# A change to a kernel

A Trainium2 kernel in raw Bass. Each change is traced through the code before it is run; then its result is given, and at the end why.

## The inputs

The reference program's inputs, by name, type and shape:

~~~text
x: float32 [3125, 128]
src: int32 [53125]
dst: int32 [53125]
edge_attr_128: float32 [53125, 128]
edge_type_32: int32 [53125]
edge_weight1: float32 [53125, 1]
L0_gnn_weight: float32 [8, 128, 128]
L0_gnn_w_comp: float32 [32, 8]
L0_gnn_bias_param: float32 [128]
L1_gnn_eps: float32 [1]
L1_gnn_W1: float32 [128, 256]
L1_gnn_b1: float32 [256]
L1_gnn_gamma: float32 [256]
L1_gnn_beta: float32 [256]
L1_gnn_W2: float32 [256, 128]
L1_gnn_b2: float32 [128]
~~~

## The kernel

This version passes the check below. Parts that the changes do not touch are left out, as marked.

~~~python
from contextlib import ExitStack
import concourse.bass as bass
from concourse import mybir
F32 = mybir.dt.float32
F16 = mybir.dt.float16
BF16 = mybir.dt.bfloat16
I32 = mybir.dt.int32
ALU = mybir.AluOpType
ACT = mybir.ActivationFunctionType
AX_X = mybir.AxisListType.X
# ... lines 11 to 20 stand in the diff
LN_EPS = 1e-5
BN_EPS = 1e-5
def gnn_resnorm_kernel(nc, x, src, dst, edge_attr, etype, norm, weight, w_comp, bias0,
                       eps, w1, b1, gamma, beta, w2, b2, out):
    N, F = x.shape
    E = src.shape[0]
    B = weight.shape[0]
    R = w_comp.shape[0]
# ... lines 29 to 34 stand in the diff
    GROUPS = T // GROUP
    NP = N + WIN - 1
    WIDE = 125
# ... lines 38 to 43 left out
    PQ = 13
    PIECES = TQ // PQ
    assert TQ % PQ == 0 and PIECES == 8 and GROUP <= PQ and PQ * 4 * B <= 512 and PQ >= GROUP
    HIGHS = -(-N // P)
    KEYS = HIGHS * WIN
    FAR = 4096.0
    PAIRS = GROUPS // PAIR
# ... lines 51 to 56 stand in the diff
    relations = nc.dram_tensor("relations", (4, TQ, P), F16, kind="Internal").ap()
    adjacency = nc.dram_tensor("adjacency", (P, PAIRS, HIGHS * SPREAD), F16, kind="Internal").ap()
    x1_table = nc.dram_tensor("x1_table", (N, F), F32, kind="Internal").ap()
    with ExitStack() as ctx:
        def sb(name, shape, dt=F32):
            return ctx.enter_context(nc.sbuf_tensor(name, shape, dt))
        def sem(name):
            return ctx.enter_context(nc.semaphore(name))
        attrs = sb("attrs", [P, 2 * GROUP, F])
        weighted = sb("weighted", [P, 2, GROUP, B, WIN])
        weighted_flat = weighted[:, :, :, :, :].rearrange("p s t b n -> p (s t b n)")
        rows_a = attrs[0:TQ, :, :].rearrange("p (i q) f -> p i q f", q=4)
# ... lines 69 to 82 stand in the diff
        coef_flat = coef[:, :, :].rearrange("p t b -> p (t b)")
        adj_flat = sb("adj_flat", [P, max(2 * HIGHS * SPREAD, 4 * PQ * P + 2 * T)], F16)
        adj_ring = adj_flat[:, 0:2 * HIGHS * SPREAD].rearrange("p (s n) -> p s n", s=2)
        assert B * WIDE <= B * F
        dst_t = adj_flat[:, 4 * PQ * P:4 * PQ * P + 2 * T].bitcast(F32)
# ... lines 88 to 93 stand in the diff
        comp_diag = sb("comp_diag", [P, 4, B])
        comp_left = sb("comp_left", [P, 4, B])
        comp_parts = sb("comp_parts", [P, 3, 4 * B], BF16)
        ident = sb("ident", [P, P])
        ident16 = sb("ident16", [P, P], F16)
        iota_key = sb("iota_key", [P, KEYS], F16)
# ... lines 100 to 117 left out
        eps_col = sb("eps_col", [P, 1])
# ... lines 119 to 125 stand in the diff
        src_slots = sb("src_slots", [P, RING * GROUP], I32)
        hot = sb("hot", [P, 2, GROUP, WIN])
        wide_hot_sb = weighted_flat[:, B * F + 2 * H:B * F + 2 * H + WIDE]
# ... lines 129 to 150 left out
        ln_std = sb("ln_std", [P, 2, CT])
# ... lines 152 to 166 stand in the diff
        norm_in = sem("norm_in")
# ... lines 168 to 172 left out
        cols_ready = sem("cols_ready")
        rows_ready = sem("rows_ready")
        comp_split = sem("comp_split")
        src_turned = sem("src_turned")
# ... lines 177 to 183 stand in the diff
        relations_out = sem("relations_out")
        etype_in = [sem(f"etype_in{i}") for i in range(4)]
        hot_built = sem("hot_built")
# ... lines 187 to 204 stand in the diff
        parts_step = sem("parts_step")
# ... lines 206 to 210 left out
        wide_slot = [sem(f"wide_slot{r}") for r in range(2)]
# ... lines 212 to 247 left out
        def wait_alone(engine, semaphore, value):
            engine.wait_ge(semaphore, value)
            engine.sem_inc(passed, 1)
        def read_flag(engine, which):
            engine.wait_ge(flag_ready, 1)
            return nc.values_load(wide_flag[0:1, 0:1], engines=(which,), min_val=0, max_val=1,
                                  skip_runtime_bounds_check_because="a comparison's result")
        def chunk_pipeline(engine, *stages, order=None):
            def step(k, s):
                for lag in order or range(len(stages)):
                    stage = stages[lag]
                    if stage is None or isinstance(k, int) and not 0 <= k - lag <= CHUNKS:
                        continue
                    rest = isinstance(k, int) and k - lag == CHUNKS
                    stage(k - lag, (s - lag) % 2, REST if rest else CHUNK)
# ... lines 263 to 277 left out
        attr_tiles = edge_attr[0:(T - 1) * P, :].rearrange("(t p) f -> p t f", p=P)
        last_edges = slice(E - P, E)
        @block.sync
        def _(sp):
# ... lines 282 to 291 stand in the diff
            load_rows(etype_rows, etype, etype_rows_in)
# ... lines 293 to 297 left out
            sp.dma_start(x_table[full:N, F:ROW], ident16[0:N - full, :].bitcast(F32)).then_inc(table_ready, 16)
# ... lines 299 to 303 left out
            with sp.Fori(0, PIECES // 4) as i:
                for s in range(4):
                    wait_alone(sp, hot_built, i * 4 + s + 1)
                    for q in range(4):
                        sp.dma_start(etype_bc[32 * q:32 * q + 32, s, :],
                                     relations[q, bass.ds((i * 4 + s) * PQ, PQ), :].rearrange("t e -> (t e)")
# ... lines 310 to 341 stand in the diff
                    wait_alone(sp, nbr_mm, b + 1)
                    sp.dma_start(adj_blocks[s].rearrange("p g h n -> p (g h n)"),
                                 adjacency[:, bass.ds(b * BLOCK, BLOCK), :].rearrange("p g n -> p (g n)")
                                 ).then_inc(adj_in[s], 16)
                load_block(0, 0)
            with sp.Else():
                def load_attr(t, rows):
                    wait_alone(sp, wide_tile[0], t + 1)
                    sp.dma_start(attrs[:, 0, :], rows).then_inc(wide_attr, 16)
# ... lines 351 to 393 left out
        def _(pool):
            nc.gpsimd.memset(ident[:, :], 0.0).then_inc(const_ready, 1)
# ... lines 396 to 400 left out
            nc.gpsimd.iota(iota_win[:, :], [[1, WIN]], base=0, channel_multiplier=0, **IMPRECISE).then_inc(const_ready, 1)
# ... lines 402 to 408 left out
            pool.wait_ge(const_ready, 10)
# ... lines 410 to 432 stand in the diff
                        pool.wait_ge(x1_out[1], 16 * (CHUNKS // 2 + 1))
                        pool.wait_ge(parts_ready, CHUNKS + 1)
                    with pool.Fori(0, T) as t:
                        wait_alone(pool, wide_slot[r], t + 1)
                        pool.indirect_dma_start(
                            gathered[:, 0, 0:table.shape[1]], None, table[:, :],
                            bass.IndirectOffsetOnAxis(src_slots[:, 0:1], 0)).then_inc(wide_gather[r], 16)
        @block.scalar
        def _(act):
            act.sem_inc(agg_relu, 2)
            act.sem_inc(out_ready, 2 * CT)
            act.sem_inc(x1_t_ready, 2)
            act.sem_inc(hidden_ready, 4)
            act.dma_start(x_table[:, 0:F], x[:, :]).then_inc(table_ready, 16)
            act.wait_ge(comp_zeroed, 1)
            for q in range(4):
# ... lines 449 to 461 stand in the diff
            act.dma_start(bias0_col[:, :], bias0.rearrange("(p a) -> p a", a=1)).then_inc(weights_in, 16)
            act.dma_start(b2_col[:, :], b2.rearrange("(p a) -> p a", a=1)).then_inc(weights_in, 16)
            for col, vec in ((b1_col, b1), (gamma_col, gamma), (beta_col, beta)):
# ... lines 465 to 469 left out
            def load_weights():
                act.dma_start(w_base, weight.rearrange("b i o -> i b o")).then_inc(weights_in, 16)
                act.dma_start(w1_sb, w1[:, :]).then_inc(weights_in, 16)
                act.dma_start(w2_sb, w2.rearrange("(j p) o -> p j o", p=P)).then_inc(weights_in, 16)
            def zero_adjacency(s, j):
# ... lines 475 to 516 stand in the diff
                load_weights()
# ... lines 518 to 529 left out
            def keep_x1(k, s, n):
                act.wait_ge(x1_turned, k + 3)
                nc.scalar.activation(x1_t[:, span(k, n)], psum[:, 4 + s, 0:n], ACT.Copy).then_inc(x1_t_ready, 1)
# ... lines 533 to 559 left out
        @block.tensor
# ... lines 561 to 582 stand in the diff
            turn(rel_rows, 1)
            turn(dstf_rows, 2)
            turn(key_rows, 3).then_inc(turned, 1)
            def coefficient_products(m, s):
                pe.wait_ge(hot_built, m + 5)
                pe.wait_ge(coef_ready, m + 1)
                for j in range(PQ):
                    for part in range(3):
                        last = nc.tensor.matmul(psum[:, 6 + s % 2, j * 4 * B:(j + 1) * 4 * B],
                                                etype_hot[:, s, j * P:(j + 1) * P], comp_parts[:, part, :],
                                                start=(part == 0), stop=(part == 2))
                last.then_inc(coef_mm, 1)
# ... lines 595 to 597 left out
            with pe.Fori(0, PIECES // 4) as i:
                for s in range(4):
                    coefficient_products(i * 4 + s, s)
# ... lines 601 to 641 stand in the diff
                    pe.wait_ge(x1_t_ready, k + 1)
                    for i, rows in tiles_of(REST if k == CHUNKS else CHUNK):
                        for c in range(3):
                            last = nc.tensor.matmul(psum[:, 4 + k % 2, i * P:i * P + rows],
                                                    x1_parts[0:rows, k * CT + i, c, :], ident16[0:rows, 0:rows],
                                                    start=(c == 0), stop=(c == 2))
                    last.then_inc(x1_turned, 1)
            def neighbours():
                def block_sums(i, b, s, first=False):
                    pe.wait_ge(adj_in[s], i * 16 + 16)
                    pe.wait_ge(nbr_added, b * BLOCK + BLOCK + 1)
# ... lines 653 to 655 left out
                    for h in range(HIGHS):
                        if first and h >= (CHUNKS - 2) * CT and h % CT == 0:
                            pe.wait_ge(parts_ready, h // CT + 1)
                        for c in range(3):
                            last = nc.tensor.matmul(psum[:, s, 0:BLOCK * SPREAD], x1_parts[:, h, c, :],
                                                    adj_blocks[s][:, :, h, :], start=(h + c == 0),
                                                    stop=(h == HIGHS - 1 and c == 2))
                    last.then_inc(nbr_mm, 1)
# ... lines 664 to 713 left out
            def turn_x1(k, s, n):
# ... lines 715 to 720 left out
                last.then_inc(x1_turned, 1)
# ... lines 722 to 724 left out
            def into_hidden(k, s, n):
                pe.wait_ge(hidden_ready, k * 2 + 2)
                for j in range(2):
                    last = nc.tensor.matmul(psum[:, 2 * s + j, 0:n], w1_sb[:, j * P:(j + 1) * P],
                                            sums[:, B, span(k, n)], start=True, stop=True)
                last.then_inc(hidden_mm, 1)
# ... lines 731 to 733 left out
            def into_out(k, s, n):
                pe.wait_ge(relu_ready, k * 2 + 2)
                pe.wait_ge(out_t_ready, k + 1)
                for j in range(2):
                    last = nc.tensor.matmul(psum[:, s, 0:n], w2_sb[:, j, :], relu_stage[:, s, j, 0:n],
                                            start=(j == 0), stop=(j == 1))
                last.then_inc(out_mm, 1)
# ... lines 741 to 746 left out
        def _(dve):
            steps = [0]
            def link(instruction):
                steps[0] += 1
                instruction.then_inc(prep, 1)
# ... lines 752 to 759 stand in the diff
            dve.sem_inc(wide_tile[0], 1)
            dve.sem_inc(wide_tile[1], 1)
            dve.sem_inc(x1_ready, 2 * CT)
            dve.sem_inc(res_ready[0], 2)
            dve.sem_inc(out_t_ready, 2)
# ... lines 765 to 768 left out
            link(nc.vector.tensor_scalar(comp_parts[:, 0, :], comp, 1.0, None, ALU.mult))
            link(nc.vector.tensor_tensor(comp_rest, comp, comp_parts[:, 0, :], ALU.subtract))
# ... lines 771 to 791 stand in the diff
                nc.vector.tensor_scalar(etype_hot[:, s, :], etype_bc[:, s, :], relation_col[:, 0:1], None,
                                        ALU.is_equal).then_inc(hot_built, 1)
# ... lines 794 to 812 stand in the diff
                relation_hot(0, s, s)
            dve.wait_ge(relations_out, 16)
# ... lines 815 to 835 stand in the diff
                nc.vector.tensor_copy(dst_t[:, :], psum[:, 2, 0:T])
                dve.wait_ge(const_ready, 13)
                link(nc.vector.tensor_scalar(own_col[:, :], iota_col[:, :], float(P - FRESH), None, ALU.is_ge))
                last_cols = [cols[:, T - 1:T] for cols in (rel_t, key_t, dst_t)]
                for last_col in last_cols:
                    last = nc.vector.tensor_scalar(last_col, last_col, FAR, own_col[:, 0:1], ALU.add, ALU.mult)
                link(last)
                for last_col in last_cols:
                    last = nc.vector.tensor_scalar(last_col, last_col, -FAR, None, ALU.add)
# ... lines 845 to 847 left out
            for s in range(4):
# ... lines 849 to 852 left out
                if s == 1:
                    dve.wait_ge(coef_ready, 4)
                    for g in range(2):
                        places_hot(g, g)
                        weight_hot(g, g)
            for s in range(4):
                coefficients(4 + s, s)
# ... lines 860 to 906 stand in the diff
                    for j in range(BLOCK):
                        window = sums_flat[:, bass.ds(firsts[j] + B * NP, SPREAD)]
                        dve.wait_ge(nbr_added, b * BLOCK + 2 * BLOCK + 1 + j)
                        nc.vector.tensor_tensor(window, psum[:, s, j * SPREAD:(j + 1) * SPREAD], window,
                                                ALU.add).then_inc(nbr_added, 1)
# ... lines 912 to 915 left out
                dve.wait_ge(nbr_added, PAIRS + 2 * BLOCK + 1)
            def edge_round(r):
# ... lines 918 to 922 left out
                with dve.Else():
                    adds = 2 if r == 0 else 1
                    with dve.Fori(0, T) as t:
                        with dve.Fori(0, WIDES) as w:
                            j = t * WIDES + w
                            dve.wait_ge(wide_add[r], j * adds + 1)
                            nc.vector.tensor_scalar(wide_hot_sb[:, :], iota_wide[:, :], wide_starts[:, bass.ds(w, 1)],
                                                    dst_t[:, bass.ds(t, 1)], ALU.add, ALU.is_equal).then_inc(wide_hot[r], 1)
                            if r == 0:
                                dve.wait_ge(wide_hot[r], j + 1)
                                nc.vector.tensor_tensor(
                                    wide_weighted[:, :, :], wide_hot_sb[:, :].unsqueeze(1).to_broadcast([P, B, WIDE]),
                                    coef[:, bass.ds(t, 1), :].rearrange("p t b -> p (t b)").unsqueeze(2)
                                    .to_broadcast([P, B, WIDE]), ALU.mult).then_inc(wide_select, 1)
# ... lines 937 to 1056 left out
~~~

## The check

Each version is built for the chip and then run in the instruction-level simulator with its race detector on. The run must end, and the outputs must be finite and agree with the reference within bounds. A version can fail by a data race, a semaphore race, a deadlock, NaN or inf, wrong values, a read of memory that it has not written, or a refusal by the build. The simulator fills memory that was never written with NaN and refuses most reads of bytes that still belong to an earlier tile.

## Change 1, to the kernel above

~~~diff
--- before.py
+++ after.py
@@ -11,10 +11,13 @@
 AX_XY = mybir.AxisListType.XY
 ENGINE = mybir.EngineType
 P = 128
-WIN = 16
+WIN = 20
 GROUP = 8
+UNIT = 2
 RING = 4
 PAIR = 2
+KEYRING = 4
+SLOTS = 4
 SPREAD = 144
 BLOCK = 2
 CHUNK = 512
@@ -29,6 +32,8 @@
     H = w1.shape[1]
     assert F == P and H == 2 * P and R == 32
     T = -(-E // P)
+    U = T // UNIT
+    GU = GROUP // UNIT
     FRESH = E - (T - 1) * P
     TQ = T // 4
     assert T == 4 * TQ and T % (GROUP * RING) == 0 and 0 < FRESH <= P
@@ -51,6 +56,9 @@
     BLOCKS = PAIRS // BLOCK
     ROW = F + P // 2
     assert PAIR * GROUP * P <= 2048 and KEYS <= 512 and FAR > KEYS and BLOCKS % 2 == 1
+    PU = PAIR * GU
+    RU = RING * GU
+    assert T == U * UNIT and 4 % UNIT == 0
     assert GROUPS == PAIR * PAIRS and PAIRS == BLOCK * BLOCKS and RING == PAIR * BLOCK and BLOCK * SPREAD <= 512
     assert HIGHS * SPREAD % GROUP == 0
     x_table = nc.dram_tensor("x_table", (N, ROW), F32, kind="Internal").ap()
@@ -69,14 +77,14 @@
         rows_b = weighted_flat[0:TQ, :].rearrange("p (i q f) -> p i q f", q=4, f=F)
         src_rows, high_rows, dst_rows = rows_a[:, 0].bitcast(I32), rows_a[:, 1].bitcast(I32), rows_a[:, 2].bitcast(I32)
         srcf_rows, dstf_rows, rel_rows, norm_rows, key_rows = rows_a[:, 3], rows_b[:, 0], rows_b[:, 1], rows_b[:, 2], rows_b[:, 3]
-        base_col = sb("base_col", [TQ, 4])
-        high_col = sb("high_col", [TQ, 4])
-        span_col = sb("span_col", [TQ, 4])
-        src_t = sb("src_t", [P, T])
+        base_col = sb("base_col", [TQ, 2])
+        high_col = sb("high_col", [TQ, 2])
+        src_i = sb("src_i", [P, T], I32)
         rel_t = sb("rel_t", [P, T])
         norm_t = sb("norm_t", [P, T])
         key_t = sb("key_t", [P, T])
-        base_row = sb("base_row", [1, GROUPS, 2 * GROUP], I32)
+        base_row = sb("base_row", [1, GROUPS, 2, GU], I32)
+        extremes = sb("extremes", [1, 8])
         flags = sb("flags", [1, 8])
         wide_flag = sb("wide_flag", [1, 1], I32)
         coef = sb("coef", [P, T, B])
@@ -88,6 +96,8 @@
         etype_bc = adj_flat[:, 0:4 * PQ * P].rearrange("p (s e) -> p s e", s=4)
         etype_rows = coef_flat[0:TQ, 0:4 * P].bitcast(I32).rearrange("p (q e) -> p q e", q=4)
         etype16_rows = coef_flat[0:TQ, 4 * P:6 * P].bitcast(F16).rearrange("p (q e) -> p q e", q=4)
+        high_row, unit_row, step_row = (coef_flat[0:1, (8 + 2 * i) * P:(8 + 2 * i) * P + U] for i in range(3))
+        assert U <= 2 * P
         etype_hot_flat = sb("etype_hot", [P, 2 * PQ * P])
         etype_hot = etype_hot_flat[:, :].bitcast(BF16).rearrange("p (s e) -> p s e", s=4)
         relation_col = sb("relation_col", [P, 1])
@@ -119,7 +129,7 @@
         one_eps = sb("one_eps", [P, 1])
         sums_flat = sb("sums_flat", [P, (B + 1) * NP + SPREAD])
         sums = sums_flat[:, 0:(B + 1) * NP].rearrange("p (b n) -> p b n", n=NP)
-        key_hot = etype_hot_flat[:, 0:GROUP * KEYS].bitcast(F16).rearrange("p (s t n) -> p s t n", s=2, n=KEYS)
+        key_hot = etype_hot_flat[:, 0:KEYRING * UNIT * KEYS // 2].bitcast(F16).rearrange("p (s t n) -> p s t n", t=UNIT, n=KEYS)
         x1_t = etype_hot_flat[:, 0:N]
         gathered = sb("gathered", [P, RING * GROUP, ROW])
         gathered_flat = gathered[:, :, :].rearrange("p t f -> p (t f)")
@@ -152,15 +162,16 @@
         ln_rstd = sb("ln_rstd", [P, 2, CT])
         ln_shift = sb("ln_shift", [P, 2, CT])
         psum = ctx.enter_context(nc.psum_tensor("psum", [P, 8, 512], F32))
-        def tile_psum(slot, i):
-            c = (i % 3) * (B + 1) * WIN
-            return psum[:, 3 * slot + i // 3, c:c + (B + 1) * WIN].rearrange("p (b n) -> p b n", n=WIN)
+        def unit_psum(u):
+            return psum[:, u % SLOTS, 0:(B + 1) * WIN].rearrange("p (b n) -> p b n", n=WIN)
         def wide_psum(b):
             return psum[:, b // 4, (b % 4) * WIDE:(b % 4 + 1) * WIDE]
-        count_stage = norm_t[:, 0:KEYS].bitcast(F16).rearrange("p (s h n) -> p s h n", s=2, n=WIN)
-        assert KEYS <= T
-        def adj_psum(j):
-            return psum[:, 6 + j % 2, 0:KEYS]
+        def adj_psum(u):
+            return psum[:, 4 + u % SLOTS, 0:KEYS]
+        def adj_counts(u):
+            return adj_psum(u).rearrange("p (h n) -> p h n", n=WIN)
+        def pair_counts(p):
+            return adj_ring[:, p % 2, :].rearrange("p (h n) -> p h n", n=SPREAD)
         const_ready = sem("const_ready")
         src_in = sem("src_in")
         rows_in = sem("rows_in")
@@ -177,7 +188,7 @@
         cols_turned = sem("cols_turned")
         turned = sem("turned")
         norm_turned = sem("norm_turned")
-        src_t_ready = sem("src_t_ready")
+        src_i_ready = sem("src_i_ready")
         flag_ready = sem("flag_ready")
         etype_rows_in = sem("etype_rows_in")
         etype16_ready = sem("etype16_ready")
@@ -187,18 +198,17 @@
         coef_mm = sem("coef_mm")
         coef_ready = sem("coef_ready")
         zeroed = sem("zeroed")
-        slots_ready = sem("slots_ready")
-        gather_in = [sem(f"gather_in{i}") for i in range(RING)]
+        gather_in = [sem(f"gather_in{i}") for i in range(RU)]
         attrs_in = [sem(f"attrs_in{i}") for i in range(2)]
         hot_ready = sem("hot_ready")
         select_ready = sem("select_ready")
-        tile_mm = sem("tile_mm")
+        counts_mm = sem("counts_mm")
         sums_mm = sem("sums_mm")
         added = sem("added")
-        key_ready = sem("key_ready")
+        keys_ready = sem("keys_ready")
         adj_zeroed = sem("adj_zeroed")
-        adj_copied = sem("adj_copied")
-        adj_added = sem("adj_added")
+        counts_copied = sem("counts_copied")
+        counts_added = sem("counts_added")
         adj_out = [sem(f"adj_out{i}") for i in range(2)]
         table_ready = sem("table_ready")
         ident_ready = sem("ident_ready")
@@ -282,10 +292,10 @@
             for s in range(2):
                 sp.sem_inc(x1_out[s], 16)
             def load_rows(rows, ap, signal):
-                sp.dma_start(rows[:, 0:3, :],
-                             ap[0:3 * TQ * P].rearrange("(q t e) -> t q e", t=TQ, e=P)).then_inc(signal, 16)
-                sp.dma_start(rows[0:TQ - 1, 3, :],
-                             ap[3 * TQ * P:(T - 1) * P].rearrange("(t e) -> t e", e=P)).then_inc(signal, 16)
+                sp.dma_start(rows[0:TQ - 1, :, :],
+                             ap[0:(T - 4) * P].rearrange("(t q e) -> t q e", q=4, e=P)).then_inc(signal, 16)
+                sp.dma_start(rows[TQ - 1:TQ, 0:3, :],
+                             ap[(T - 4) * P:(T - 1) * P].rearrange("(t q e) -> t q e", q=3, e=P)).then_inc(signal, 16)
                 sp.dma_start(rows[TQ - 1:TQ, 3, :],
                              ap[last_edges].rearrange("(t e) -> t e", e=P)).then_inc(signal, 16)
             load_rows(src_rows, src, src_in)
@@ -310,32 +320,27 @@
                                      .partition_broadcast(32)).then_inc(etype_in[s], 16)
             wide = read_flag(sp, ENGINE.SP)
             with sp.If(wide < 1):
-                def load_attrs(g, s, last, first=False):
-                    if not first:
-                        wait_alone(sp, sums_mm, g - 1)
-                    lo = s % 2 * GROUP
+                def load_attrs(g):
+                    if g >= 2:
+                        sp.wait_ge(sums_mm, (g - 1) * GU)
+                    lo = g % 2 * GROUP
+                    last = g + 1 == GROUPS
                     sp.dma_start(attrs[:, lo:lo + GROUP - 1, :],
-                                 attr_tiles[:, bass.ds(g * GROUP, GROUP - 1), :]).then_inc(attrs_in[s % 2], 16)
+                                 attr_tiles[:, g * GROUP:g * GROUP + GROUP - 1, :]).then_inc(attrs_in[g % 2], 16)
                     sp.dma_start(attrs[:, lo + GROUP - 1, :],
                                  edge_attr[last_edges, :] if last else
-                                 edge_attr[bass.ds((g * GROUP + GROUP - 1) * P, P), :]).then_inc(attrs_in[s % 2], 16)
-                def store_adjacency(i, s):
-                    wait_alone(sp, adj_added, (i * RING + s) * GROUP + GROUP + 2)
-                    sp.dma_start(adjacency[:, bass.ds(i * BLOCK + s // PAIR, 1), :].rearrange("p g n -> p (g n)"),
-                                 adj_ring[:, s // PAIR, :]).then_inc(adj_out[s // PAIR], 16)
-                load_attrs(0, 0, False, first=True)
-                load_attrs(1, 1, False, first=True)
-                with sp.Fori(0, GROUPS // RING - 1) as i:
-                    for s in range(RING):
-                        load_attrs(i * RING + s + 2, s, False)
-                        if s % PAIR == PAIR - 1:
-                            store_adjacency(i, s)
-                for s in range(RING):
-                    g = GROUPS - RING + s
+                                 edge_attr[(g * GROUP + GROUP - 1) * P:(g + 1) * GROUP * P, :]).then_inc(attrs_in[g % 2], 16)
+                def store_adjacency(p):
+                    sp.wait_ge(counts_added, p * (PU - 1) + PU - 1)
+                    sp.dma_start(adjacency[:, p:p + 1, :].rearrange("p g n -> p (g n)"),
+                                 adj_ring[:, p % 2, :]).then_inc(adj_out[p % 2], 16)
+                load_attrs(0)
+                load_attrs(1)
+                for g in range(GROUPS):
                     if g + 2 < GROUPS:
-                        load_attrs(g + 2, s, g + 3 == GROUPS)
-                    if s % PAIR == PAIR - 1:
-                        store_adjacency(GROUPS // RING - 1, s)
+                        load_attrs(g + 2)
+                    if g % PAIR == PAIR - 1:
+                        store_adjacency(g // PAIR)
                 for s in range(2):
                     sp.wait_ge(adj_out[s], 16 * (GROUPS // RING))
                 def load_block(b, s):
@@ -410,23 +415,24 @@
             nc.gpsimd.iota(iota_key[:, :], [[1, KEYS]], base=0, channel_multiplier=0, **IMPRECISE).then_inc(const_ready, 1)
             nc.gpsimd.memset(zero_col[:, :], 0.0).then_inc(const_ready, 1)
             nc.gpsimd.memset(ln_eps_col[:, :], LN_EPS).then_inc(const_ready, 1)
-            def gather_group(g, s):
-                wait_alone(pool, slots_ready, g + 1)
-                for j in range(s * GROUP, (s + 1) * GROUP):
+            def gather_unit(u):
+                if u >= RU:
+                    pool.wait_ge(counts_mm, u - RU + 1)
+                for t in range(u * UNIT, (u + 1) * UNIT):
                     pool.indirect_dma_start(
-                        gathered[:, j, :], None, x_table[:, :],
-                        bass.IndirectOffsetOnAxis(src_slots[:, j:j + 1], 0)).then_inc(gather_in[s], 16)
+                        gathered[:, t % (RING * GROUP), :], None, x_table[:, :],
+                        bass.IndirectOffsetOnAxis(src_i[:, t:t + 1], 0)).then_inc(gather_in[u % RU], 16)
+            pool.wait_ge(src_i_ready, 1)
             pool.wait_ge(table_ready, 48)
-            for s in range(RING):
-                gather_group(s, s)
+            for u in range(RU):
+                gather_unit(u)
             wide = read_flag(pool, ENGINE.Pool)
             with pool.If(wide < 1):
-                with pool.Fori(1, GROUPS // RING) as i:
-                    for s in range(RING):
-                        gather_group(i * RING + s, s)
+                for u in range(RU, U):
+                    gather_unit(u)
             with pool.Else():
-                for s in range(RING):
-                    pool.wait_ge(gather_in[s], 16 * GROUP)
+                for s in range(RU):
+                    pool.wait_ge(gather_in[s], 16 * UNIT)
                 for r, table in enumerate((x_table, x1_table)):
                     if r == 1:
                         pool.wait_ge(x1_out[0], 16 * (CHUNKS // 2 + 2))
@@ -449,13 +455,6 @@
                 act.dma_start(comp_diag[32 * q:32 * q + 32, q, :], w_comp[:, :]).then_inc(comp_in, 16)
             act.wait_ge(const_ready, 2)
             nc.scalar.activation(ident16[:, :], ident[:, :], ACT.Copy).then_inc(ident_ready, 1)
-            def copy_slots(g, s):
-                act.wait_ge(tile_mm, g * GROUP + GROUP)
-                nc.scalar.activation(src_slots[:, s * GROUP:(s + 1) * GROUP],
-                                     src_t[:, bass.ds(g * GROUP, GROUP)], ACT.Copy).then_inc(slots_ready, 1)
-            act.wait_ge(src_t_ready, 1)
-            for s in range(RING):
-                copy_slots(s, s)
             act.wait_ge(const_ready, 13)
             nc.scalar.activation(sums_flat[:, :], zero_col[:, 0:1].to_broadcast([P, (B + 1) * NP + SPREAD]),
                                  ACT.Copy).then_inc(zeroed, 1)
@@ -475,42 +474,46 @@
                 size = HIGHS * SPREAD // GROUP
                 nc.scalar.activation(adj_ring[:, s, j * size:(j + 1) * size], zero_col[:, 0:1].to_broadcast([P, size]),
                                      ACT.Copy).then_inc(adj_zeroed, 1)
-            def count_step(i, s, zeroes, slots):
-                g = i * RING + s
-                zeroes = zeroes and s % PAIR == PAIR - 1
-                slot = (s + 1) // PAIR % 2
-                if zeroes and not (isinstance(i, int) and g < PAIR):
-                    act.wait_ge(adj_out[slot], i * 16 + (16 if slot == 0 else 0))
-                for j in range(GROUP):
-                    act.wait_ge(tile_mm, (g + RING) * GROUP + j + 1)
-                    act.wait_ge(adj_added, g * GROUP + j + 1)
-                    nc.scalar.activation(count_stage[:, j % 2, :, :], adj_psum(j).rearrange("p (h n) -> p h n", n=WIN),
-                                         ACT.Copy).then_inc(adj_copied, 1)
-                    if zeroes:
-                        zero_adjacency(slot, j)
-                if slots:
-                    copy_slots(g + RING, s)
+            def copy_counts(u):
+                p, j = u // PU, u % PU
+                if u % GU == 0:
+                    offsets = nc.values_load_multi_w_load_instructions(
+                        base_row[0:1, u // GU, 1, :], engines=(ENGINE.Activation,), min_val=0, max_val=SPREAD - WIN,
+                        skip_runtime_bounds_check_because="the flag says so")[1]
+                    places[:] = offsets
+                counts, target = adj_counts(u), pair_counts(p)
+                if j == 0:
+                    act.wait_ge(adj_zeroed, (p + 1) * GROUP)
+                else:
+                    act.wait_ge(counts_copied, u)
+                act.wait_ge(counts_mm, u + 1)
+                if j == 0:
+                    nc.scalar.activation(target[:, :, 0:WIN], counts, ACT.Copy).then_inc(counts_copied, 1)
+                else:
+                    nc.scalar.activation(target[:, :, bass.ds(places[u % GU] + 1, WIN - 1)], counts[:, :, 1:WIN],
+                                         ACT.Copy).then_inc(counts_copied, 1)
+            places = [None] * GU
             with act.If(wide < 1):
-                act.sem_inc(adj_copied, 2)
                 act.wait_ge(coef_ready, PIECES + 2)
                 for j in range(GROUP):
                     zero_adjacency(0, j)
-                for s in range(RING):
-                    count_step(0, s, True, True)
-                with act.Fori(1, GROUPS // RING - 1) as i:
-                    for s in range(RING):
-                        count_step(i, s, True, True)
-                act.wait_ge(select_ready, GROUPS - RING)
-                load_weights()
-                for s in range(RING):
-                    count_step(GROUPS // RING - 1, s, s < PAIR, False)
+                for u in range(U):
+                    p, j = u // PU, u % PU
+                    copy_counts(u)
+                    if p + 1 < PAIRS:
+                        if j == 0 and p >= 1:
+                            act.wait_ge(adj_out[(p + 1) % 2], 16 * ((p + 1) // 2))
+                        zero_adjacency((p + 1) % 2, j)
+                    if u == U - RU:
+                        act.wait_ge(select_ready, GROUPS - RING)
+                        load_weights()
             def wide_slots(r):
                 with act.If(wide > 0):
-                    for s in range(RING):
-                        act.wait_ge(gather_in[s], 16 * GROUP)
+                    for s in range(RU):
+                        act.wait_ge(gather_in[s], 16 * UNIT)
                     with act.Fori(0, T) as t:
                         act.wait_ge(wide_tile[r], t + 1)
-                        nc.scalar.activation(src_slots[:, 0:1], src_t[:, bass.ds(t, 1)], ACT.Copy).then_inc(wide_slot[r], 1)
+                        nc.scalar.activation(src_slots[:, 0:1], src_i[:, bass.ds(t, 1)], ACT.Copy).then_inc(wide_slot[r], 1)
             wide_slots(0)
             with act.If(wide > 0):
                 act.wait_ge(round_done[0], 1)
@@ -561,22 +564,23 @@
         def _(pe):
             pe.sem_inc(x1_turned, 2)
             pe.sem_inc(coef_mm, 4)
-            pe.sem_inc(tile_mm, RING * GROUP)
             pe.sem_inc(nbr_mm, 2)
             pe.sem_inc(agg_turned, 2)
             pe.sem_inc(out_mm, 2)
             pe.sem_inc(out_turned, 2)
             def turn(rows, bank):
+                turned_rows = psum[:, bank, 0:T].rearrange("p (t q) -> p q t", q=4)
                 for q in range(4):
-                    last = nc.tensor.transpose(psum[:, bank, q * TQ:(q + 1) * TQ], rows[:, q, :], ident[0:TQ, 0:TQ])
+                    last = nc.tensor.transpose(turned_rows[:, q, :], rows[:, q, :], ident[0:TQ, 0:TQ])
                 return last
             pe.wait_ge(const_ready, 2)
             pe.wait_ge(srcf_ready, 1)
             turn(srcf_rows, 0).then_inc(src_turned, 1)
             pe.wait_ge(cols_ready, 1)
-            for bank, col in ((4, base_col), (5, span_col)):
-                for q in range(4):
-                    last = nc.tensor.matmul(psum[0:1, bank, q * TQ:(q + 1) * TQ], col[:, q:q + 1],
+            for bank, col in ((4, base_col), (5, high_col)):
+                unit_rows = psum[0:1, bank, 0:U].rearrange("p (t h) -> p h t", h=2)
+                for h in range(2):
+                    last = nc.tensor.matmul(unit_rows[:, h, :], col[:, h:h + 1],
                                             ident[0:TQ, 0:TQ], start=True, stop=True)
             last.then_inc(cols_turned, 1)
             pe.wait_ge(rows_ready, 1)
@@ -601,41 +605,37 @@
             wide = read_flag(pe, ENGINE.PE)
             def narrow_sums():
                 pe.wait_ge(coef_ready, PIECES + 2)
-                def sums_start(i, s):
-                    g = i * RING + s
-                    turns, s = (i, s) if s < RING else (i + 1, 0)
-                    pe.wait_ge(gather_in[s], turns * 16 * GROUP + 16 * GROUP)
-                    pe.wait_ge(attrs_in[s % 2], turns * 64 + s // 2 * 32 + 32)
-                    pe.wait_ge(select_ready, g + 1)
-                    pe.wait_ge(added, g * GROUP + GROUP + 1)
-                def sums_of_tile(s, j):
-                    s = s % RING
-                    ps = tile_psum(s % 2, j)
-                    nc.tensor.matmul(ps[:, 0:B, :], gathered[:, s * GROUP + j, 0:F], weighted[:, s % 2, j, :, :],
-                                     start=True, stop=True)
-                    last = nc.tensor.matmul(ps[:, B, :], attrs[:, s % 2 * GROUP + j, :], hot[:, s % 2, j, :],
-                                            start=True, stop=True)
-                    if j == GROUP - 1:
-                        last.then_inc(sums_mm, 1)
-                def step(i, s, more):
-                    g = i * RING + s
-                    if more:
-                        sums_start(i, s + 1)
-                    for j in range(GROUP):
-                        if more:
-                            sums_of_tile(s + 1, j)
-                        pe.wait_ge(key_ready, g * GROUP + j + 1)
-                        pe.wait_ge(adj_copied, g * GROUP + j + 1)
-                        nc.tensor.matmul(adj_psum(j), gathered[:, s * GROUP + j, F:ROW].bitcast(F16),
-                                         key_hot[:, s % 2, j, :], start=True, stop=True).then_inc(tile_mm, 1)
-                sums_start(0, 0)
-                for j in range(GROUP):
-                    sums_of_tile(0, j)
-                with pe.Fori(0, GROUPS // RING - 1) as i:
-                    for s in range(RING):
-                        step(i, s, True)
-                for s in range(RING):
-                    step(GROUPS // RING - 1, s, s < RING - 1)
+                def sums_of_unit(u):
+                    g, s = u // GU, u // GU % 2
+                    pe.wait_ge(gather_in[u % RU], (u // RU + 1) * 16 * UNIT)
+                    if u % GU == 0:
+                        pe.wait_ge(attrs_in[s], (g // 2 + 1) * 32)
+                        pe.wait_ge(select_ready, g + 1)
+                    if u >= SLOTS:
+                        pe.wait_ge(added, u - SLOTS + 1)
+                    ps = unit_psum(u)
+                    for i in range(UNIT):
+                        nc.tensor.matmul(ps[:, 0:B, :], gathered[:, (u * UNIT + i) % (RING * GROUP), 0:F],
+                                         weighted[:, s, (u * UNIT + i) % GROUP, :, :],
+                                         start=(i == 0), stop=(i == UNIT - 1))
+                    for i in range(UNIT):
+                        j = (u * UNIT + i) % GROUP
+                        last = nc.tensor.matmul(ps[:, B, :], attrs[:, s * GROUP + j, :], hot[:, s, j, :],
+                                                start=(i == 0), stop=(i == UNIT - 1))
+                    last.then_inc(sums_mm, 1)
+                def counts_of_unit(u):
+                    pe.wait_ge(keys_ready, (u + 1) * UNIT)
+                    if u >= SLOTS:
+                        v = u - SLOTS
+                        pe.wait_ge(counts_copied, v + 1)
+                        pe.wait_ge(counts_added, v - v // PU)
+                    for i in range(UNIT):
+                        last = nc.tensor.matmul(adj_psum(u), gathered[:, (u * UNIT + i) % (RING * GROUP), F:ROW].bitcast(F16),
+                                                key_hot[:, u % KEYRING, i, :], start=(i == 0), stop=(i == UNIT - 1))
+                    last.then_inc(counts_mm, 1)
+                for u in range(U):
+                    sums_of_unit(u)
+                    counts_of_unit(u)
             def turn_late_x1():
                 for k in range(CHUNKS - 2, CHUNKS + 1):
                     pe.wait_ge(parts_ready, k + 1)
@@ -752,8 +752,6 @@
                 dve.wait_ge(prep, steps[0])
             dve.sem_inc(hot_built, 4)
             dve.sem_inc(coef_ready, 2)
-            dve.sem_inc(added, 2 * GROUP + 1)
-            dve.sem_inc(adj_added, 2)
             dve.sem_inc(nbr_added, 2 * BLOCK + 1)
             dve.sem_inc(wide_add[0], 1)
             dve.sem_inc(wide_add[1], 1)
@@ -771,21 +769,20 @@
             link(nc.vector.tensor_scalar(comp_parts[:, 1, :], comp_rest, 1.0, None, ALU.mult))
             nc.vector.tensor_tensor(comp_parts[:, 2, :], comp_rest, comp_parts[:, 1, :], ALU.subtract).then_inc(comp_split, 1)
             dve.wait_ge(src_turned, 1)
-            nc.vector.tensor_copy(src_t[:, :], psum[:, 0, 0:T]).then_inc(src_t_ready, 1)
+            nc.vector.tensor_copy(src_i[:, :], psum[:, 0, 0:T]).then_inc(src_i_ready, 1)
             dve.wait_ge(etype_rows_in, 16 * 3)
             nc.vector.tensor_copy(etype16_rows[:, :, :], etype_rows[:, :, :]).then_inc(etype16_ready, 1)
             dve.wait_ge(rows_in, 16 * 3)
             link(nc.vector.tensor_copy(dstf_rows[:, :, :], dst_rows[:, :, :]))
-            nc.vector.tensor_reduce(base_col[:, :], dstf_rows[:, :, :], AX_X, ALU.min)
-            link(nc.vector.tensor_reduce(high_col[:, :], dstf_rows[:, :, :], AX_X, ALU.max))
-            nc.vector.tensor_tensor(span_col[:, :], high_col[:, :], base_col[:, :], ALU.subtract).then_inc(cols_ready, 1)
+            by_unit = lambda rows: rows.rearrange("p (h i) e -> p h (i e)", h=2)
+            nc.vector.tensor_reduce(high_col[:, :], by_unit(dstf_rows), AX_X, ALU.max)
+            nc.vector.tensor_reduce(base_col[:, :], by_unit(dstf_rows), AX_X, ALU.min).then_inc(cols_ready, 1)
+            dve.wait_ge(cols_ready, 1)
             nc.vector.tensor_scalar(high_rows, src_rows, P.bit_length() - 1, None, ALU.logical_shift_right)
-            link(nc.vector.tensor_tensor(rel_rows, dstf_rows[:, :, :],
-                                         base_col[:, :].unsqueeze(2).to_broadcast([TQ, 4, P]), ALU.subtract))
+            link(nc.vector.tensor_tensor(by_unit(rel_rows), by_unit(dstf_rows),
+                                         base_col[:, :].unsqueeze(2).to_broadcast([TQ, 2, UNIT * P]), ALU.subtract))
             nc.vector.scalar_tensor_tensor(key_rows, high_rows, float(WIN), rel_rows, ALU.mult,
                                            ALU.add).then_inc(rows_ready, 1)
-            coef_view = coef[:, :, :].rearrange("p (q t) b -> p t q b", q=4)
-            norm_view = norm_t[:, :].rearrange("p (q t) -> p t q", q=4)
             def relation_hot(i, m, s):
                 dve.wait_ge(etype_in[s], i * 64 + 64)
                 dve.wait_ge(coef_mm, m + 1)
@@ -794,19 +791,19 @@
             def coefficients(m, s):
                 dve.wait_ge(coef_mm, m + 5)
                 nc.vector.tensor_tensor(
-                    coef_view[:, bass.ds(m * PQ, PQ), :, :],
-                    psum[:, 6 + s % 2, 0:PQ * 4 * B].rearrange("p (t q b) -> p t q b", q=4, b=B),
-                    norm_view[:, bass.ds(m * PQ, PQ), :].unsqueeze(3).to_broadcast([P, PQ, 4, B]),
+                    coef[:, m * PQ * 4:(m + 1) * PQ * 4, :],
+                    psum[:, 6 + s % 2, 0:PQ * 4 * B].rearrange("p (t b) -> p t b", b=B),
+                    norm_t[:, m * PQ * 4:(m + 1) * PQ * 4].unsqueeze(2).to_broadcast([P, PQ * 4, B]),
                     ALU.mult).then_inc(coef_ready, 1)
             def places_hot(g, s):
                 nc.vector.tensor_tensor(
-                    hot[:, s % 2, :, :], rel_t[:, bass.ds(g * GROUP, GROUP)].unsqueeze(2).to_broadcast([P, GROUP, WIN]),
+                    hot[:, s % 2, :, :], rel_t[:, g * GROUP:(g + 1) * GROUP].unsqueeze(2).to_broadcast([P, GROUP, WIN]),
                     iota_win[:, :].unsqueeze(1).to_broadcast([P, GROUP, WIN]), ALU.is_equal).then_inc(hot_ready, 1)
             def weight_hot(g, s):
                 dve.wait_ge(hot_ready, g + 1)
                 nc.vector.tensor_tensor(
                     weighted[:, s % 2, :, :, :], hot[:, s % 2, :, :].unsqueeze(2).to_broadcast([P, GROUP, B, WIN]),
-                    coef[:, bass.ds(g * GROUP, GROUP), :].unsqueeze(3).to_broadcast([P, GROUP, B, WIN]),
+                    coef[:, g * GROUP:(g + 1) * GROUP, :].unsqueeze(3).to_broadcast([P, GROUP, B, WIN]),
                     ALU.mult).then_inc(select_ready, 1)
             dve.wait_ge(const_ready, 10)
             for s in range(2):
@@ -815,21 +812,30 @@
             dve.wait_ge(norm_turned, 1)
             nc.vector.tensor_copy(norm_t[:, :], psum[:, 0, 0:T])
             dve.wait_ge(cols_turned, 1)
-            base_psum = psum[0:1, 4, 0:T].rearrange("p (g j) -> p g j", j=GROUP)
-            behind = base_row[:, :, GROUP:2 * GROUP]
-            link(nc.vector.tensor_copy(base_row[:, :, 0:GROUP], base_psum))
-            nc.vector.tensor_reduce(flags[:, 0:1], psum[0:1, 5, 0:T], AX_X, ALU.max)
-            by_pair = lambda ap: ap.rearrange("p (g h) j -> p g h j", h=PAIR)
-            link(nc.vector.tensor_tensor(by_pair(behind), by_pair(base_psum),
-                                         by_pair(base_row[:, :, :])[:, :, 0:1, 0:1].to_broadcast([1, PAIRS, PAIR, GROUP]),
-                                         ALU.subtract))
-            nc.vector.tensor_reduce(flags[:, 1:2], behind.rearrange("p g j -> p g j"), AX_XY, ALU.max)
-            link(nc.vector.tensor_reduce(flags[:, 2:3], behind, AX_XY, ALU.min))
-            nc.vector.tensor_scalar(flags[:, 4:5], flags[:, 0:1], float(WIN), None, ALU.is_ge)
-            nc.vector.tensor_scalar(flags[:, 5:6], flags[:, 1:2], float(SPREAD - WIN + 1), None, ALU.is_ge)
-            link(nc.vector.tensor_scalar(flags[:, 6:7], flags[:, 2:3], 0.0, None, ALU.is_lt))
+            nc.vector.tensor_copy(unit_row[:, :], psum[0:1, 4, 0:U])
+            link(nc.vector.tensor_copy(high_row[:, :], psum[0:1, 5, 0:U]))
+            unit_bases = unit_row[:, :].rearrange("p (g j) -> p g j", j=GU)
+            in_pairs = lambda ap: ap.rearrange("p (g h) j -> p g h j", h=PAIR)
+            ahead, behind = base_row[:, :, 0, :], base_row[:, :, 1, :]
+            nc.vector.tensor_copy(ahead, unit_bases)
+            nc.vector.tensor_tensor(in_pairs(behind), in_pairs(unit_bases),
+                                    in_pairs(unit_bases)[:, :, 0:1, 0:1].to_broadcast([1, PAIRS, PAIR, GU]),
+                                    ALU.subtract)
+            link(nc.vector.tensor_tensor(step_row[:, :], high_row[:, :], unit_row[:, :], ALU.subtract))
+            nc.vector.tensor_reduce(extremes[:, 0:1], step_row[:, :], AX_X, ALU.max)
+            nc.vector.tensor_reduce(extremes[:, 1:2], behind, AX_XY, ALU.max)
+            link(nc.vector.tensor_reduce(extremes[:, 2:3], behind, AX_XY, ALU.min))
+            link(nc.vector.tensor_tensor(step_row[:, 0:U - 1], unit_row[:, 1:U], unit_row[:, 0:U - 1], ALU.subtract))
+            link(nc.vector.tensor_reduce(extremes[:, 3:4], step_row[:, 0:U - 1], AX_X, ALU.max))
+            link(nc.vector.tensor_tensor(step_row[:, 0:U - 1], unit_row[:, 1:U], high_row[:, 0:U - 1], ALU.subtract))
+            link(nc.vector.tensor_reduce(extremes[:, 4:5], step_row[:, 0:U - 1], AX_X, ALU.min))
+            nc.vector.tensor_scalar(flags[:, 0:1], extremes[:, 0:1], float(WIN), None, ALU.is_ge)
+            nc.vector.tensor_scalar(flags[:, 1:2], extremes[:, 1:2], float(SPREAD - WIN + 1), None, ALU.is_ge)
+            nc.vector.tensor_scalar(flags[:, 2:3], extremes[:, 2:3], 0.0, None, ALU.is_lt)
+            nc.vector.tensor_scalar(flags[:, 3:4], extremes[:, 3:4], float(WIN), None, ALU.is_ge)
+            link(nc.vector.tensor_scalar(flags[:, 4:5], extremes[:, 4:5], 0.0, None, ALU.is_lt))
             dve.wait_ge(turned, 1)
-            nc.vector.tensor_reduce(wide_flag[:, :], flags[:, 4:7], AX_X, ALU.max).then_inc(flag_ready, 1)
+            nc.vector.tensor_reduce(wide_flag[:, :], flags[:, 0:5], AX_X, ALU.max).then_inc(flag_ready, 1)
             def columns():
                 nc.vector.tensor_copy(rel_t[:, :], psum[:, 1, 0:T])
                 nc.vector.tensor_copy(key_t[:, :], psum[:, 3, 0:T])
@@ -860,47 +866,45 @@
             dve.wait_ge(coef_ready, PIECES + 2)
             dve.wait_ge(zeroed, 1)
             wide = read_flag(dve, ENGINE.DVE)
-            def keys_hot(g, s, j):
-                nc.vector.tensor_scalar(key_hot[:, s % 2, j, :], iota_key[:, :], key_t[:, bass.ds(g * GROUP + j, 1)],
-                                        None, ALU.is_equal).then_inc(key_ready, 1)
-            def step(i, s, select_more, keys_more):
-                g = i * RING + s
-                def places(lo, most, why):
-                    return nc.values_load_multi_w_load_instructions(
-                        base_row[0:1, bass.ds(g, 1), lo:lo + GROUP].rearrange("p g j -> p (g j)"),
-                        engines=(ENGINE.DVE,), min_val=0, max_val=most, skip_runtime_bounds_check_because=why)[1]
-                bases = places(0, N - 1, "bases are node numbers")
-                offsets = places(GROUP, SPREAD - WIN, "the flag says so")
-                dve.wait_ge(sums_mm, g + 1)
-                if select_more:
-                    places_hot(g + 2, s)
-                for j in range(GROUP):
-                    window = sums[:, :, bass.ds(bases[j], WIN)]
-                    counts = adj_ring[:, s // PAIR, :].rearrange("p (h n) -> p h n", n=SPREAD)[:, :, bass.ds(offsets[j], WIN)]
-                    dve.wait_ge(added, (g + 2) * GROUP + j + 1)
-                    nc.vector.tensor_tensor(window, tile_psum(s % 2, j), window, ALU.add).then_inc(added, 1)
-                    if keys_more:
-                        keys_hot(g + 1, s + 1, j)
-                    if j == 0:
-                        dve.wait_ge(adj_zeroed, (i * BLOCK + s // PAIR + 1) * GROUP)
-                    dve.wait_ge(adj_copied, g * GROUP + j + 3)
-                    dve.wait_ge(adj_added, g * GROUP + j + 2)
-                    nc.vector.tensor_tensor(counts, count_stage[:, j % 2, :, :], counts, ALU.add).then_inc(adj_added, 1)
-                    if select_more and j == 0:
-                        weight_hot(g + 2, s)
+            def keys_hot(u):
+                if u >= KEYRING:
+                    dve.wait_ge(counts_mm, u - KEYRING + 1)
+                for i in range(UNIT):
+                    t = u * UNIT + i
+                    nc.vector.tensor_scalar(key_hot[:, u % KEYRING, i, :], iota_key[:, :], key_t[:, t:t + 1],
+                                            None, ALU.is_equal).then_inc(keys_ready, 1)
             def narrow_sums():
-                for j in range(GROUP):
-                    keys_hot(0, 0, j)
-                with dve.Fori(0, GROUPS // RING - 1) as i:
-                    for s in range(RING):
-                        step(i, s, True, True)
-                for s in range(RING):
-                    step(GROUPS // RING - 1, s, s < RING - 2, s < RING - 1)
-                dve.wait_ge(added, T + 2 * GROUP + 1)
+                for u in range(KEYRING - 1):
+                    keys_hot(u)
+                for u in range(U):
+                    g, p, k = u // GU, u // PU, u % GU
+                    if k == 0:
+                        places = nc.values_load_multi_w_load_instructions(
+                            base_row[0:1, g, :, :].rearrange("p h j -> p (h j)"), engines=(ENGINE.DVE,), min_val=0,
+                            max_val=N - 1, skip_runtime_bounds_check_because="bases are node numbers")[1]
+                        shares = [nc.s_assert_within(place, 0, SPREAD - WIN, skip_runtime_bounds_check_because=
+                                                     "the flag says so") for place in places[GU:2 * GU]]
+                    dve.wait_ge(sums_mm, u + 1)
+                    window = sums[:, :, bass.ds(places[k], WIN)]
+                    if u:
+                        dve.wait_ge(added, u)
+                    nc.vector.tensor_tensor(window, unit_psum(u), window, ALU.add).then_inc(added, 1)
+                    if k == GU - 1 and g + 2 < GROUPS:
+                        places_hot(g + 2, g)
+                        weight_hot(g + 2, g)
+                    if u + KEYRING - 1 < U:
+                        keys_hot(u + KEYRING - 1)
+                    if u % PU:
+                        dve.wait_ge(counts_copied, u + 1)
+                        if u % PU > 1:
+                            dve.wait_ge(counts_added, u - 1 - u // PU)
+                        shared = pair_counts(p)[:, :, bass.ds(shares[k], 1)]
+                        nc.vector.tensor_tensor(shared, adj_counts(u)[:, :, 0:1], shared, ALU.add).then_inc(counts_added, 1)
+                dve.wait_ge(added, U)
             def neighbours():
                 def block(b, s):
                     firsts = nc.values_load_multi_w_load_instructions(
-                        base_row[0:1, :, :].rearrange("p (g h) j -> p g (h j)", h=PAIR)[:, bass.ds(b * BLOCK, BLOCK), 0],
+                        base_row[0:1, :, 0, :].rearrange("p (g h) j -> p g h j", h=PAIR)[:, bass.ds(b * BLOCK, BLOCK), 0, 0],
                         engines=(ENGINE.DVE,), min_val=0,
                         max_val=N - 1, skip_runtime_bounds_check_because="bases are node numbers")[1]
                     dve.wait_ge(nbr_mm, b + 3)
~~~

### Trace

1. The diff, hunk by hunk.
 - Constants: WIN 16 to 20, UNIT=2, KEYRING=4, SLOTS=4; U = T/2, GU = 4, PU = 8, RU = 16.
 - Row tiles: `base_col`, `high_col` become [TQ,2]; `src_t` becomes `src_i` in I32; `base_row` becomes [1,GROUPS,2,GU]; `extremes` is new.
 - `high_row`, `unit_row`, `step_row` alias `coef_flat`; `key_hot` is re-cut.
 - PSUM: `unit_psum` uses banks 0-3, `adj_psum` banks 4-7. `count_stage` goes.
 - Semaphores: `counts_mm`, `keys_ready`, `counts_copied`, `counts_added`, `src_i_ready`, 16 `gather_in`.
 - SP: row layout t = 4p+q, unrolled attrs loads and adjacency stores.
 - Pool: gathers per unit. Act: `copy_counts`, zeroing. PE: strided transposes, two-tile accumulation. DVE: flags, coefficients, unit loop.

2. Sizes. TQ = 13·8 = 104, so T = 416, U = 208, GROUPS = 52, PAIRS = 26, BLOCKS = 13 (odd). The asserts `T % 32 == 0` and `U <= 2 * P` hold: 416 = 13·32, 208 <= 256. `KEYS <= 512` gives HIGHS <= 25 at WIN 20. HIGHS depends on N, which the inputs give as 3125, so HIGHS is 25. The old `assert KEYS <= T` gave HIGHS <= 26. The ring bound `HIGHS * SPREAD % GROUP` is 144-divisible. HIGHS is not 26, and WIN=20 leaves 25·20 = 500.

3. Row loading. `ap[0:(T-4)*P].rearrange("(t q e) -> t q e", q=4)` fills rows 0..102, then row 103 columns 0..2 from three tiles, then the last edges: three DMAs, matching the `16 * 3` waits. Edge tile 4p+q lands at [p,q]. `turn` writes `psum[:, bank, 0:T].rearrange("p (t q) -> p q t", q=4)[:, q, :]`, a stride-4 fp32 output of 104 columns, so column 4t+q. Fp32 transposes write fp32; the Trainium skill's PSUM page restricts stepped transposes only for 1- and 2-byte elements. Four transposes fill disjoint columns of one bank, and a later first_mm clears bits, not data. Consistent.

4. Etype order. `relations[q, piece*PQ...]` carries 13 rows for each q, flattened (t e). Matmul j yields columns j·4·B + q·B + b through `comp_parts` of width 4B. The new coefficients write uses tiles m·52..m·52+51, viewed as (t b), so tile 52m+4j+q. That agrees with the new layout. `PQ*4*B <= 512` gives B <= 9. The runtime index m occurs only in Python loops now? The visible callers are `coefficients(4+s, s)`, and the elided lines before include the body of another `for s in range(4)`. Slices of Python ints work.

5. Unit rows. `high_col` reduces "p (h i) e -> p h (i e)" with h=2: two tiles per unit, unit index 2p+h. The matmul `unit_rows[:, h, :]` writes [1,104] stride 2 from `col[:, h:h+1]` and the identity; column 2t+h. Good. The order of reductions: high first, then base with `cols_ready`; DVE waits `cols_ready` 1 before reading `base_col`. Does completion of the second cover the first for PE? DVE is strict FIFO, and PE reads `high_col` after `cols_ready` as old code read both through a linked chain. The two reductions have no link between them, but engine order makes the first finish earlier. Closed by in-order completion on the same queue (the Trainium skill, on PSUM: VectorE queues are strict FIFO).

6. Is `coef_flat` free for `unit_row`? `etype_rows` is columns 0..511, `etype16_rows` 512..767; the new rows start at 8·128 = 1024, 1280, 1536, each 208 long, ending 1744. Coef is 416·B columns, with 1744 fitting for B >= 5 only (4: 1664). At B = 4, a slice 1536:1744 would overrun. `weighted_flat[:, B*F + 2*H : B*F+2*H+WIDE]` must fit in 2·8·B·20 = 320B: 128B+512+125 <= 320B gives B >= 4; with the old WIN=16, 256B-128B >= 637 requires B >= 5. Also rows_b needs 16·128 = 2048 <= 256B, so B >= 8. So B = 8 (or 9): coef is 3328 columns. Fits. The elided `comp` views may alias coef? Not seen; `comp_left` is separate. The coefficients overwrite only after the flag links on DVE: `coefficients` come after the flag chain, in order, with `dve.wait_ge(prep)` behind each link. `unit_row` is on DVE only, so no cross-engine reader.

7. PSUM bounds. `unit_psum` width (B+1)·WIN = 9·20 = 180 <= 512. SBUF growth: `weighted` 2·8·8·20·4 = 10240 B against 8192, +2048; `hot` +256; `iota_key` and `iota_win` a little; `key_hot` occupies 4·2·500/2 = 2000 fp32 of 2·13·128 = 3328, fitting. `src_i` equals `src_t`, and `base_row` shrinks from 52·16 to 52·8 words (−1664 B). Net about +0.8 KiB. The slack cannot be formed.

8. `base_row` bases: copied from fp32 `unit_bases` into I32, and `behind` into I32. `extremes[1:2]` reduces I32 `behind` into fp32. It is read after a link covering `behind`? `link(tensor_tensor(step_row...))` follows `behind` in order, so waiting on prep covers it. Next: `extremes 0` reads `step_row`, then `link(extremes[2:3])` precedes the rewrite. `extremes[4]` is linked before flags. `flags[:, 0:5]` follow, last one linked. Are `narrow_sums` register loads of `base_row` on DVE and Activation ordered? Both follow `flag_ready` through `read_flag`, after every link. Act's read also follows `wide`.

9. DVE `dve.wait_ge(turned, 1)` then bank copies; psum bank 0 is later written by norm transposes; unchanged shape. Bank 4/5 are read by DVE and then PE uses banks 4-7 for counts after `coef_ready` PIECES+2. Bank 6/7 hold coefficients; `pe.wait_ge(coef_ready, PIECES + 2)` heads `narrow_sums`. Banks 0-3: bank 1, 2, 3 are read by `columns()` before the last coefficients. Closed.

10. First trips on PE. u=0: `gather_in[0]` >= 32 (two gathers), `attrs_in[0]` >= 32, `select_ready` >= 1. Then keys >= 2. u=4: added >= 1, and for counts v=0: copied >= 1, added >= 0. u=5: v=1, copied >= 2, `counts_added` >= 1−0 = 1, which the DVE add of unit 1 supplies. v=8: 8−1 = 7, seven adds in pair 0. v=9: 9−1 = 8. Right.
 PSUM accumulation in a unit: two groups, `ps[:, 0:B]` closed before `ps[:, B]` opens, in the same bank. The second start clears bits but not data. Fine.

11. Bank conflict question: Act reads `counts[:, :, 1:WIN]` of unit u while DVE reads column 0 of the same bank. DVE waits `counts_copied >= u+1`, so Act has finished with that unit's bank. Act at u+1 is in another bank. At j=0 Act copies all 20 columns and DVE does not read. Closed.

12. `adj_ring` writes. Act j=0 writes target columns 0..19; j>0 writes `places+1 .. places+19` by copy, not add, relying on unit bases never behind the previous high (flag 4: base[u+1] >= high[u]). Only column 0 can be shared with the prior unit's high. But prior unit's copy also wrote zeros beyond its high, which the next overwrites with true counts, fine. DVE adds column `shares[k]`, which holds previous unit's value, or zero. Could a later Act copy overwrite earlier data? Its columns start at base+1 > high of all earlier. Could the previous window fall short of base? Then zeroed, fine. Flag 3 (step >= WIN) restricts that anyway.
 Ordering: Act copy u+1 writes places[u+1]+1.., and DVE add of u reads and writes column share[u] <= share[u+1], so below. Disjoint bytes, even unordered: share[u] < share[u+1]+1. DVE add of u+1 waits copied u+2, so follows Act's writes. Conversely, Act copy u+1 never touches share[u]. But the DVE add of u at share[u] when the copy of u−1 covers it: done. DVE add order: u%PU > 1 waits `counts_added >= u-1-u//PU`. u=2: 1, the add of unit 1. u=10: 9−1 = 8: seven of pair 0 plus unit 9. Right. Would a race detector object to dynamic slices? A detector at simulation sees real addresses; Act's run is 19 columns strided over h by SPREAD. Offsets <= 124, +20 = 144 in bound. Disjoint.

13. Zeroing. Pair p+1's slot is cleared in 8 chunks while pair p is copied; `adj_out[(p+1)%2] >= 16*((p+1)//2)`: p=1 clears slot 0 after the first store, 16. p=2: slot 1, 3//2 = 1, 16. `adj_zeroed` for pair p needs (p+1)·8. Act waits on that. DVE's adds come after copies. Store waits p·7+7 adds; unit 8p+7's add waits the last copy. Pair p's last add covers all. SP end wait `16 * (GROUPS // RING)` = 13 per slot. Good.

14. Attrs: `load_attrs(g+2)` waits `sums_mm >= (g+1)*4`, releasing group g; PE group g waits (g//2+1)·32. Two DMAs share one semaphore: the next fill's increments occur only after group g is consumed. Fine. `gather_in[u%RU]` 16 slots with 32 each; the refill waits `counts_mm >= u-15`, after both sums and counts of that slot. Closed.

15. DVE/PE cycle: `keys_hot(u)` waits `counts_mm >= u-3`; at iteration u it builds u+3 needing counts u−1+1 = u. PE's counts u−1 need keys 2u, built at iteration u−4, and `counts_added` up to v = u−5. DVE at u has passed. Before that DVE waits `sums_mm >= u+1`; PE sums u come after counts u−1, in order. PE counts u−1 need `counts_copied` u−4: Act needs counts u−5. No cycle. `places_hot(g+2)` follows `sums_mm` for the last unit of g, overwriting slot g%2 whose matmuls are complete. `hot` in `weight_hot` waits `hot_ready >= g+3`; same-engine window ordering ok.
 Act's `load_weights` at u = 192 waits `select_ready >= 48`: DVE issues select for g=47 at u=183. Its DMA writes `w_base` in a view not printed; it previously waited the same count.

16. Key equality. `key = high*WIN + rel` with rel per unit; KEYS = HIGHS·20 up to 500, exact in fp16. Last column adjustments with FAR unchanged. Partial-window: duplicated edges masked, fresh edges kept. Duplicates of the last tile's edges still count in high/base: they belong to tile T−2, so unit U−1's base is unaffected as both tiles are in that unit (T even).

17. Wide path: `src_slots` from I32 `src_i` by activation Copy, values exact below 2^24. Gathers use slots 0..31 before and Act waits each of 16 for 32. Pool waits also. `pool.wait_ge(src_i_ready, 1)` orders the offsets. `neighbours` reads `base_row[..., 0, :]` at group 0 of a pair, j=0: correct unit base.

18. Semaphore seeds removed: `added`, `adj_added`, `adj_copied`, `tile_mm` seeds go with waits now starting at 0. `counts_copied` at Act: `wait_ge(counts_copied, u)` for u>0 and j>0; at j=0 no self-wait, but `adj_zeroed` supplies later order. The wide path uses `wide_add`; elided lines might wait on old names, though none printed does.

19. Weighing: every ring count closes, and the layouts agree. The riskiest access is Act's 19-column copy beside DVE's shared-column add in `adj_ring`; `dve.wait_ge(counts_copied, u + 1)` and the `extremes[:, 4:5]` flag close it. What remains open is SBUF slack. The forecast is a pass.

Verdict before the run: it passes the check (chance of passing: 73 in 100).

### Result

The version passed the check. It also gave the right result on a Trainium2 chip.

## Why change 1 passed

A near version failed with a data race:

~~~text
RaceCondition: Single-core race (core 0)
WRITE(adj_flat) without proper synchronization with prior op WRITE(adj_flat) which is Activation instruction #25, but this WRITE is only synchronized with Activation instructions through #24.
Prior Instruction I-2192 : ACT Activation wait:S[counts_mm]>=1 out=[dt.float16@adj_flat_set:[[7488, 128], [144, 25], [1, 20]]] in=[dt.float32@psum_set+2048:[[4096, 128], [1, 500]], 0, 1, 0] func=ActivationFunctionType.Copy  update:S[counts_copied]++1
[cut]
~~~

From that version to this one:

~~~diff
--- before.py
+++ after.py
@@ -485,4 +485,6 @@
                 if j == 0:
                     act.wait_ge(adj_zeroed, (p + 1) * GROUP)
+                else:
+                    act.wait_ge(counts_copied, u)
                 act.wait_ge(counts_mm, u + 1)
                 if j == 0:
~~~

The tightest place is two successive copies by the Activation engine into one `adj_ring` slot. Unit 0 writes `target[:, :, 0:WIN]`, columns 0 to 19 of each 144-wide row. Unit 1 writes 19 columns from `places[u % GU] + 1`. The flag keeps that place below 20, so the windows overlap unless it is 19. The overlapping cells must end with unit 1's counts, not with the zeros unit 0 copied past its own highest node. `act.wait_ge(counts_copied, u)` makes each later copy of a pair wait for all earlier copies. A pair's first copy waits on `adj_zeroed` instead.

The near version lacks only that wait. Its message names I-2192, whose `wait:S[counts_mm]>=1` and `[144, 25], [1, 20]` output mark it as unit 0's copy, Activation instruction #25. The second write, synchronised only through #24, is cut off; it is likely unit 1's copy. The deciding rule comes from the message: overlapping writes need synchronisation, and here issue order on one engine did not supply it. The shared-column add is kept after its own unit's copy by `dve.wait_ge(counts_copied, u + 1)`, and it lies below the next copy's first column. What a chip does without the added wait was not run.

The trace in hindsight. The forecast was right. Step 12 decided most of it: the copied columns, the shared-column add and the 144 bound close. But step 12 relies on "which the next overwrites" without asking what orders two Activation copies. Step 18 quotes the wait that does, yet step 19 names the DVE add as the riskiest access, so the real risk was only touched. Step 5 took DVE queue order as completion order; the run raised no race there. Open doubt settled: the version built, so space sufficed; the message's 25 high blocks give 500 keys, within `KEYS <= 512`. Step 15 left the unprinted `w_base` view open, and step 7's space total was partial.

To carry over. When overlapping adds are replaced by plain copies whose windows overlap, check that each copy waits on the completion of the previous one, even when both are issued by the same engine.
